# Pipelined attention and feed-forward layers with a routed top-1 expert gate

A Trainium2 kernel in raw Bass, and a series of changes to it. Each change is traced through the code, then its result is given.

The kernel runs L transformer layers over four batches as a software pipeline: slot n = 4 * l + j does attention for item n, the second normalisation for item n - 1 and the feed-forward product for item n - 2. Layers 0 and 1 are unrolled, layers 2 and 3 run in a Fori loop, and the remaining layers and two emptying slots are unrolled again. Beside the layers, gpsimd scatters the normalised tokens into sorted_x by expert, sp loads ten groups of four tiles into xs with their weights in wb, PE and DVE apply the experts, and sp stores ys to sorted_y. In the last layer gpsimd gathers the rows back into gate, and weigh scales them, the last batch in the first emptying slot. Every engine walks the same slots in its own program order, and counted semaphores order the engines and DMAs against each other.

## The inputs

The reference program's inputs, by name, type and shape:

~~~text
L0_attn_x: float32 [4, 1024, 128]
L0_attn_ln1_w: float32 [6, 128]
L0_attn_ln1_b: float32 [6, 128]
L0_attn_wq: float32 [6, 128, 128]
L0_attn_wk: float32 [6, 128, 128]
L0_attn_wv: float32 [6, 128, 128]
L0_attn_wo: float32 [6, 128, 128]
L0_attn_bo: float32 [6, 128]
L0_attn_ln2_w: float32 [6, 128]
L0_attn_ln2_b: float32 [6, 128]
L0_attn_w1: float32 [6, 128, 512]
L0_attn_w2: float32 [6, 512, 128]
L0_ffn_router_w: float32 [8, 128]
L0_ffn_router_b: float32 [8]
L0_ffn_expert_w: float32 [8, 128, 128]
L0_ffn_expert_b: float32 [8, 128]
~~~

## The kernel

This version passes the check below. Parts that the changes do not touch are left out, as marked.

~~~python
from contextlib import ExitStack
import concourse.bass as bass
from concourse import mybir
ALU = mybir.AluOpType
ACT = mybir.ActivationFunctionType
AX_X = mybir.AxisListType.X
F32 = mybir.dt.float32
F32R = mybir.dt.float32r
I32 = mybir.dt.int32
U32 = mybir.dt.uint32
BF16 = mybir.dt.bfloat16
EPS = 1e-5
SLOPE = 0.01
def build_program(nc, x_in, ln_params, wq, wk, wv, wo, bo, w1, w2, router_wT, router_b, expert_wT, expert_b, out):
    NBATCH, T, D = x_in.shape
    L = wq.shape[0]
    FF = w1.shape[2]
    E = router_wT.shape[1]
    H = 8
    DH = D // H
    P = 128
    NT = T // P
    HALF = T // 2
    NC = FF // P
    NF = 2 * NC
    assert NBATCH == 4 and D == P and NT == 8 and NC == 4 and E == 8
    with ExitStack() as ctx:
        def sb(name, shape, dt=F32):
            return ctx.enter_context(nc.sbuf_tensor(name, shape, dt))
        def ps(name, shape):
            return ctx.enter_context(nc.psum_tensor(name, shape, F32))
        def sem(name):
            return ctx.enter_context(nc.semaphore(name))
# ... lines 34 to 39 left out
        X = sb("X", [P, NBATCH, T])
        gate = sb("gate", [P, NBATCH, T])
        wq_all = sb("wq_all", [P, L, D])
        wk_all = sb("wk_all", [P, L, D])
# ... lines 44 to 87 left out
        xn2_hi = sb("xn2_hi", [P, T], F32R)
        xn2_lo = sb("xn2_lo", [P, T], F32R)
        hsl = sb("hsl", [P, 2, HALF])
        hid = sb("hid", [P, NC, HALF])
        last_hi = sb("last_hi", [P, T], F32R)
        last_lo = sb("last_lo", [P, T], F32R)
        rwT = sb("rwT", [P, E])
        rb_bc = sb("rb_bc", [P, E])
        lg = sb("lg", [P, NT, E])
        lmax = sb("lmax", [P, NT])
        eq = sb("eq", [P, NT, E])
        lmax2 = sb("lmax2", [P, NT])
        le = sb("le", [P, NT, E])
        lsum = sb("lsum", [P, NT])
        TT = NBATCH * NT
        SLOTS = TT + E
        GROUP = 4
        NGROUP = SLOTS // GROUP
        LOOPED = (2, 4)
        top_weight = sb("top_weight", [P, TT])
        onehot = sb("onehot", [P, TT, E], BF16)
        earlier = sb("earlier", [P, P], BF16)
        earlier_f = sb("earlier_f", [P, P])
        every = sb("every", [P, P], BF16)
        ones256 = sb("ones256", [P, TT * E])
        tile_row = sb("tile_row", [P, SLOTS], I32)
        tile_row_f = sb("tile_row_f", [P, SLOTS])
        in_tile = sb("in_tile", [P, E, TT])
        running = sb("running", [P, E, TT])
        count = sb("count", [P, E])
        count_neg = sb("count_neg", [P, E], I32)
        pad_int = sb("pad_int", [P, E], I32)
        pad = sb("pad", [P, E])
        pad_run = sb("pad_run", [P, E])
        pad_before = sb("pad_before", [P, E])
        first_row = sb("first_row", [P, E])
        place = sb("place", [P, TT, E])
        row = sb("row", [P, TT])
        row_index = sb("row_index", [P, TT], U32)
        begun = sb("begun", [P, SLOTS, E])
        tile_expert_f = sb("tile_expert_f", [P, SLOTS])
        tile_expert = sb("tile_expert", [P, SLOTS], I32)
        expert_all = sb("expert_all", [P, E, 2 * D])
        zeros = sb("zeros", [P, T])
        xs = sb("xs", [P, GROUP, D])
        xsT = sb("xsT", [P, GROUP * P])
        wb = sb("wb", [P, GROUP, 2 * D])
        ys = sb("ys", [P, GROUP, D])
        sorted_x = nc.dram_tensor("sorted_x", [SLOTS * P, D], F32).ap()
        sorted_y = nc.dram_tensor("sorted_y", [SLOTS * P, D], F32).ap()
        expert_rows = nc.dram_tensor("expert_rows", [E, P, 2 * D], F32).ap()
        WARM_UP = 64
        def expert_tokens(b):
            return hid[:, 2 * (b % 2):2 * (b % 2) + 2, :].rearrange("p c t -> p (c t)")
        def turned_in(l, j):
            if isinstance(l, int):
                g = 3 * (l - 2) + j + 1
                return g if 0 <= g < NGROUP and j < 3 and 4 * l + j >= 6 else None
            return 3 * l + (j - 5) if j < 3 else None
        def applied_in(l, j):
            return turned_in(l, j - 1) if j >= 1 else None
        S = {}
        def sig(name):
            if name not in S:
                S[name] = sem(name)
            return S[name]
        def wait(eng, name, value):
            if isinstance(value, int) and value <= 0:
                return
            eng.wait_ge(sig(name), value)
        def parts(f):
            if isinstance(f, int) and f == 4 * L - 1:
                return last_hi[:, :], last_lo[:, :]
            return xn2_hi[:, :], xn2_lo[:, :]
        def emptying(n, k):
            return isinstance(n, int) and n == 4 * L + k
        def tile(a, t):
            return a[:, t * P:(t + 1) * P]
        def by_head(a):
            return a.rearrange("p (g d) -> p g d", d=DH)
        def over_head(a):
            return a.unsqueeze(2).broadcast_to([P, NT * H, DH])
        def xb(a, b, lo=0, n=T):
            if isinstance(b, int):
                return a[:, b, lo:lo + n]
            return a[:, :, :].rearrange("p b t -> p (b t)")[:, bass.ds(b * T + lo, n)]
        def of_layer(a, l, lo, n):
            flat = a[:, :, :, :].rearrange("p l c d -> p (l c d)") if len(a.shape) == 4 \
                else a[:, :, :].rearrange("p l d -> p (l d)")
            w = flat.shape[1] // L
            if isinstance(l, int):
                return flat[:, l * w + lo:l * w + lo + n]
            return flat[:, bass.ds(l * w + lo, n)]
        def param(k, l):
            if isinstance(l, int):
                return lnp[:, k, l:l + 1]
            return lnp[:, k, bass.ds(l, 1)]
        def slots(eng, slot):
            for j in range(4):
                slot(0, j)
            for j in range(4):
                slot(1, j)
            with eng.Fori(*LOOPED) as l:
                for j in range(4):
                    slot(l, j)
            for l in range(LOOPED[1], L):
                for j in range(4):
                    slot(l, j)
            for j in range(2):
                slot(L, j)
        def items(l, j):
            def there(lag):
                if isinstance(l, int):
                    n = 4 * l + j - lag
                    return 0 <= n < 4 * L
                return True
            return (there(0), l), (there(1), l if j >= 1 else l - 1), (there(2), l if j >= 2 else l - 1)
        def norm1_next(l, j):
            n = 4 * l + j
            return not isinstance(n, int) or n + 1 < 4 * L
        block = ctx.enter_context(nc.Block())
        @block.sync
        def _(sp):
            sp.dma_start(xraw[:, 0, :], x_in[0].rearrange("(p t) d -> p (t d)", p=P)) \
                .then_inc(sig("x_first_loaded"), 16)
            for b in range(1, NBATCH):
                sp.dma_start(xraw[:, b, :], x_in[b].rearrange("(p t) d -> p (t d)", p=P)) \
                    .then_inc(sig("x_loaded"), 16)
            for l in range(L):
                sp.dma_start(wk_all[:, l, :], wk[l]).then_inc(sig("attn_loaded"), 16)
                sp.dma_start(wq_all[:, l, :], wq[l]).then_inc(sig("attn_loaded"), 16)
                sp.dma_start(wv_all[:, l, :], wv[l]).then_inc(sig("attn_loaded"), 16)
                sp.dma_start(wo_all[:, l, :], wo[l]).then_inc(sig("attn_loaded"), 16)
                sp.dma_start(w1_all[:, l, :], w1[l]).then_inc(sig("ffn_loaded"), 16)
                sp.dma_start(w2_all[:, l, :, :], w2[l].rearrange("(p c) d -> p c d", c=NC)) \
                    .then_inc(sig("ffn_loaded"), 16)
            sp.dma_start(expert_all[:, :, 0:D], expert_wT).then_inc(sig("expert_loaded"), 16)
            sp.dma_start(expert_all[:, :, D:2 * D],
                         expert_b.rearrange("(a e) d -> a e d", a=1).broadcast_to([P, E, D])) \
                .then_inc(sig("expert_loaded"), 16)
            sp.wait_ge(sig("zeros_ready"), 1)
            rows = sorted_x.rearrange("(p r) d -> p (r d)", p=P)
            for k in range(SLOTS // NT):
                sp.dma_start(rows[:, k * T:(k + 1) * T], zeros[:, :]).then_inc(sig("rows_zeroed"), 16)
            sp.wait_ge(sig("expert_loaded"), 32)
            sp.dma_start(expert_rows.rearrange("e p c -> p e c"), expert_all[:, :, :]) \
                .then_inc(sig("sorted_rows_out"), 16)
            def rows_of(a, g):
                a = a.rearrange("(g s p) d -> p g s d", s=GROUP, p=P)
                a = a[:, g:g + 1, :, :] if isinstance(g, int) else a[:, bass.ds(g, 1), :, :]
                return a.rearrange("p g s d -> p (g s) d")
            def slot(l, j):
                g = applied_in(l, j)
                if g is not None:
                    sp.wait_ge(sig("ys_ready"), g + 1)
                    sp.dma_start(rows_of(sorted_y, g), ys[:, :, :]).then_inc(sig("sorted_rows_out"), 16)
                g = turned_in(l, j)
                if g is not None:
                    sp.dma_start(xs[:, :, :], rows_of(sorted_x, g)).then_inc(sig("sorted_loaded"), 16)
                    for k in range(GROUP):
                        at = tile_expert[0:1, g * GROUP + k:g * GROUP + k + 1] if isinstance(g, int)                             else tile_expert[0:1, bass.ds(g * GROUP + k, 1)]
                        e = sp.value_load(at, min_val=0, max_val=E - 1)
                        sp.dma_start(wb[:, k, :], expert_rows[bass.ds(e, 1), :, :].rearrange("a p c -> p (a c)"))                             .then_inc(sig("sorted_loaded"), 16)
            sp.wait_ge(sig("sorted_rows_out"), 16)
            sp.wait_ge(sig("scattered"), 16 * TT)
            sp.wait_ge(sig("tile_expert_ready"), 1)
            slots(sp, slot)
            for b in range(NBATCH - 1):
                sp.wait_ge(sig("out_ready"), b + 1)
# ... lines 257 to 265 left out
        def _(pe):
            def transposes(dst, src):
                for t in range(NT):
                    last = nc.tensor.transpose(tile(dst, t), tile(src, t), ident[:, :])
                return last
            def split_product(dst, hi_w, lo_w, hi_x, lo_x):
                nc.tensor.matmul(dst, hi_w, hi_x, start=True, stop=False)
                nc.tensor.matmul(dst, lo_w, hi_x, start=False, stop=False)
                return nc.tensor.matmul(dst, hi_w, lo_x, start=False, stop=True)
            def normalised_tiles(b):
                pe.wait_ge(sig("x0_ready"), b + 1)
                wait(pe, "xn0T_ready", b)
                transposes(psH[:, :, :].rearrange("p a t -> p (a t)"), X[:, b, :]).then_inc(sig("t0_done"), 1)
            def logits(b):
                pe.wait_ge(sig("router_loaded"), 32)
                pe.wait_ge(sig("xn0T_ready"), b + 1)
                wait(pe, "lg_ready", b)
                for t in range(NT):
                    lo = (b * NT + t) * E
                    last = nc.tensor.matmul(psY[:, lo:lo + E], tile(expert_tokens(b), t), rwT[:, :],
                                            start=True, stop=True)
                last.then_inc(sig("logits_done"), 1)
            def ranks():
                pe.wait_ge(sig("onehot_ready"), NBATCH)
                pe.wait_ge(sig("earlier_ready"), 1)
                pe.wait_ge(sig("ones_ready"), 1)
                chosen = onehot[:, :, :].rearrange("p t e -> p (t e)")
                nc.tensor.matmul(psY[:, 0:TT * E], earlier[:, :], chosen, start=True, stop=True)
                nc.tensor.matmul(psY[:, TT * E:2 * TT * E], every[:, :], chosen, start=True, stop=True) \
                    .then_inc(sig("ranks_done"), 1)
            def route_step(n, i):
                if n == 0 and i in (1, 3, 6):
                    normalised_tiles((1, 3, 6).index(i))
                if n == 0 and i in (2, 4, 7):
                    logits((2, 4, 7).index(i))
                if n == 1 and i == 0:
                    normalised_tiles(3)
                if n == 1 and i == 1:
                    logits(3)
                if n == 1 and i == 6:
                    ranks()
            def turn_rows(g):
                pe.wait_ge(sig("sorted_loaded"), 16 * (GROUP + 1) * (g + 1))
                for k in range(GROUP):
                    last = nc.tensor.transpose(psS[:, k * P:(k + 1) * P], xs[:, k, :], ident[:, :])
                last.then_inc(sig("xs_turned"), 1)
            def apply_expert(g):
                pe.wait_ge(sig("xsT_ready"), g + 1)
                for k in range(GROUP):
                    last = nc.tensor.matmul(psS[:, k * P:(k + 1) * P], tile(xsT, k), wb[:, k, 0:D], start=True, stop=True)
                last.then_inc(sig("ys_done"), 1)
# ... lines 317 to 319 left out
            def w1_step(f, i):
                half, c = i // NC, i % NC
                if isinstance(f, int) and f == 0 and i < 2:
                    pe.wait_ge(sig("xn0T_ready"), NBATCH)
                if c == 0:
                    pe.wait_ge(sig("xn2_lo_ready"), 2 * f + half + 1)
                wait(pe, "hid_ready", NF * f + i - 1)
                cols = slice(half * HALF, (half + 1) * HALF)
                hi, lo = parts(f)
                split_product(psH[:, i % 2, :], w1_hi[:, c, :], w1_lo[:, c, :], hi[:, cols], lo[:, cols]) \
                    .then_inc(sig("h_done"), 1)
            def w2_step(f, l, i):
                c = i % NC
                pe.wait_ge(sig("hid_ready"), NF * f + i + 1)
                if isinstance(f, int) and f == 0 and i == 0:
                    pe.wait_ge(sig("row_ready"), 1)
                if c == 0:
                    wait(pe, "y_added", 2 * f + i // NC)
                for t in range(4):
                    last = nc.tensor.matmul(tile(psY, t), tile(hid[:, i % NC, :], t), of_layer(w2_all, l, c * D, D),
                                            start=(c == 0 and t == 0), stop=(c == NC - 1), skip_group_check=True)
                if c == NC - 1:
                    last.then_inc(sig("y_done"), 1)
            def norm2_transposes(n, attn):
                if attn:
                    wait(pe, "xh2_ready", NT * n)
                    pe.wait_ge(sig("qsmT_ready"), n + 1)
                else:
                    pe.wait_ge(sig("xh2_ready"), NT * (n - 1) + 4)
                    pe.wait_ge(sig("xh2b_ready"), 1)
                transposes(psT, xh2).then_inc(sig("t2_done"), 1)
            def slot(l, j):
                (attn, _), (norm2, _), (ffn, lf) = items(l, j)
                n = 4 * l + j
                f = n - 2
                def ffn_step(i):
                    if ffn:
# ... lines 357 to 360 left out
                        if i >= 2:
                            w2_step(f, lf, i - 2)
                    elif attn:
                        route_step(n, i)
                    if i == 2 and applied_in(l, j) is not None:
                        apply_expert(applied_in(l, j))
                    if i == 8 and turned_in(l, j) is not None:
                        turn_rows(turned_in(l, j))
                ffn_step(0)
# ... lines 370 to 398 left out
                if attn:
                    pe.wait_ge(sig("expkT_ready"), n + 1)
                    wait(pe, "mix_ready", n)
                    if applied_in(l, j) is not None:
                        pe.wait_ge(sig("ys_ready"), applied_in(l, j) + 1)
                    pe.wait_ge(sig("bias_ready"), l + 1)
# ... lines 405 to 446 left out
            transposes(psT, xh1[:, 0, :]).then_inc(sig("t1_done"), 1)
            slots(pe, slot)
        @block.scalar
        def _(act):
# ... lines 451 to 455 left out
            def normalise_input(b):
                act.wait_ge(sig("in_shift"), b + 1)
                for t in range(NT):
                    last = nc.scalar.activation(xb(X, b, t * P, P), xb(xraw, b, t * P, P), ACT.Identity,
                                                bias=shift[:, 2 + b % 2, t:t + 1], scale=rstd[:, 2 + b % 2, t:t + 1])
                last.then_inc(sig("x0_ready"), 1)
            def feature_major(b):
                act.wait_ge(sig("t0_done"), b + 1)
                wait(act, "logits_done", b - 1)
                nc.scalar.activation(expert_tokens(b), psH[:, :, :].rearrange("p a t -> p (a t)"), ACT.Copy) \
                    .then_inc(sig("xn0T_ready"), 1)
            def router_exponentials(b):
                act.wait_ge(sig("lsub_ready"), b + 1)
                nc.scalar.activation(le[:, :, :], lg[:, :, :], ACT.Exp).then_inc(sig("lexp_ready"), 1)
# ... lines 470 to 482 left out
            def rows_by_feature(g):
                act.wait_ge(sig("xs_turned"), g + 1)
                nc.scalar.activation(xsT[:, :], psS[:, :], ACT.Copy).then_inc(sig("xsT_ready"), 1)
# ... lines 486 to 492 left out
            def silu(b):
                act.wait_ge(sig("weighted"), b + 1)
                nc.scalar.activation(gate[:, b, :], gate[:, b, :], ACT.Silu).then_inc(sig("gate_ready"), 1)
            def slot(l, j):
                (attn, _), (norm2, _), (ffn, _) = items(l, j)
                n = 4 * l + j
                f = n - 2
                def slope(i):
                    if ffn:
                        act.wait_ge(sig("h_done"), NF * f + i + 1)
                        nc.scalar.activation(hsl[:, i % 2, :], psH[:, i % 2, :], ACT.Copy, scale=SLOPE) \
                            .then_inc(sig("hsl_ready"), 1)
                    elif attn:
                        route_step(n, i)
                def normalise(norm, tiles):
                    if not (norm2, norm1_next(l, j))[norm == 0]:
                        return
# ... lines 510 to 521 left out
                def feature_major_norm2():
                    act.wait_ge(sig("t2_done"), n)
                    wait(act, "xn2_lo_ready", 2 * (n - 1))
                    if j == 1:
                        act.wait_ge(sig("ln2_staged"), l + 1)
                    nc.scalar.activation(xn2[:, :], psT[:, :], ACT.Identity, bias=lns[:, 3:4], scale=lns[:, 2:3]) \
                        .then_inc(sig("xn2_ready"), 1)
# ... lines 529 to 578 left out
        def _(dve):
            def tile_statistics(norm, name, src, tiles=range(NT)):
                for t in tiles:
                    last = nc.vector.bn_stats(st[:, norm, t, :], src(t))
                last.then_inc(sig(name + "_st"), 1)
# ... lines 584 to 597 left out
            def input_statistics(b, half):
                tile_statistics(2 + b % 2, "in", lambda t: xb(xraw, b, t * P, P), range(4 * half, 4 * half + 4))
            def input_variances(b):
                wait(dve, "x0_ready", b - 1)
                token_statistics(2 + b % 2, "in", 2 * b + 2, b + 1)
# ... lines 603 to 627 left out
            def top_weights(b):
                dve.wait_ge(sig("lexp_ready"), b + 1)
                nc.vector.tensor_reduce(lsum[:, :], le[:, :, :], AX_X, ALU.add).then_inc(sig("lsum_ready"), 1)
                dve.wait_ge(sig("lsum_ready"), b + 1)
                nc.vector.reciprocal(top_weight[:, b * NT:(b + 1) * NT], lsum[:, :]).then_inc(sig("top_weight_ready"), 1)
            def places():
                def after(step):
                    dve.wait_ge(sig("place_step"), step)
                def whole(a):
                    return a[:, :, :].rearrange("p a b -> p (a b)")
# ... lines 638 to 681 left out
                nc.vector.tensor_tensor(place[:, :, :], place[:, :, :], onehot[:, :, :], ALU.mult) \
                    .then_inc(sig("place_step"), 1)
                nc.vector.tensor_tensor(begun[:, :, :], tile_row_f[:, :].unsqueeze(2).broadcast_to([P, SLOTS, E]),
                                        first_row[:, :].unsqueeze(1).broadcast_to([P, SLOTS, E]), ALU.is_ge) \
                    .then_inc(sig("place_step"), 1)
                after(16)
# ... lines 688 to 691 left out
                nc.vector.tensor_copy(row_index[:, :], row[:, :]).then_inc(sig("row_ready"), 1)
                nc.vector.tensor_scalar(tile_expert[:, :], tile_expert_f[:, :], -1.0, None, ALU.add) \
                    .then_inc(sig("tile_expert_ready"), 1)
            def route_step(n, i):
                if n == 0 and i in (2, 4, 6):
                    route((2, 4, 6).index(i))
                if n == 0 and i in (3, 5, 7):
                    top_weights((3, 5, 7).index(i))
                if n == 1 and i == 1:
                    route(3)
                if n == 1 and i == 2:
                    top_weights(3)
                if n == 1 and i == 6:
                    places()
            def expert_bias(g):
                dve.wait_ge(sig("ys_done"), g + 1)
                dve.wait_ge(sig("sorted_rows_out"), 16 * (g + 1))
                nc.vector.tensor_tensor(ys[:, :, :], psS[:, :].rearrange("p (k d) -> p k d", d=D), wb[:, :, D:2 * D],
                                        ALU.add).then_inc(sig("ys_ready"), 1)
            def normalise_rest(item, batch, par):
                dve.wait_ge(sig("ln1_shift"), item + 1)
                wait(dve, "g_done", item - 1)
                for t in range(4, 8):
                    last = nc.vector.tensor_scalar(tile(xh1[:, par, :], t), xb(X, batch, t * P, P),
                                                   rstd[:, 0, t:t + 1], shift[:, 0, t:t + 1], ALU.mult, ALU.add)
                last.then_inc(sig("xh1b_ready"), 1)
            def norm1_half(batch, half):
                tile_statistics(0, "ln1", lambda t: xb(X, batch, t * P, P), range(4 * half, 4 * half + 4))
            dve.wait_ge(sig("x_first_loaded"), 16)
            input_statistics(0, 0)
# ... lines 722 to 749 left out
            def stage_w1(l):
                wait(dve, "h_done", NF * (4 * l))
                nc.vector.tensor_copy(w1_hi[:, :, :],
                                      of_layer(w1_all, l, 0, FF).rearrange("p (m c) -> p c m", c=NC)) \
                    .then_inc(sig("w1_hi_ready"), 1)
            def add_y(f, batch, half):
                dve.wait_ge(sig("y_done"), 2 * f + half + 1)
                nc.vector.tensor_tensor(xb(X, batch, half * HALF, HALF), xb(X, batch, half * HALF, HALF), psY[:, :],
                                        ALU.add).then_inc(sig("y_added"), 1)
            def gated(b, half=None):
                cols = slice(0, T) if half is None else slice(half * HALF, (half + 1) * HALF)
                dve.wait_ge(sig("gate_ready"), b + 1)
                dve.wait_ge(sig("y_added"), 2 * (4 * L - NBATCH + b) + (2 if half is None else half + 1))
                nc.vector.tensor_tensor(gate[:, b, cols], gate[:, b, cols], X[:, b, cols], ALU.mult) \
                    .then_inc(sig("gated"), 1)
                if half is not None:
                    dve.wait_ge(sig("gated"), NBATCH + half)
                    nc.vector.tensor_tensor(xraw[:, b, cols], xraw[:, b, cols], gate[:, b, cols], ALU.add) \
                        .then_inc(sig("last_out_ready"), 1)
            def slot(l, j):
# ... lines 770 to 775 left out
                def leaky(i):
                    if ffn:
                        dve.wait_ge(sig("hsl_ready"), NF * f + i + 1)
                        nc.vector.tensor_tensor(hid[:, i % NC, :], psH[:, i % 2, :], hsl[:, i % 2, :], ALU.max) \
                            .then_inc(sig("hid_ready"), 1)
                    elif attn:
                        route_step(n, i)
                def high_part(f):
                    dve.wait_ge(sig("xn2_ready"), f + 1)
                    nc.vector.tensor_copy(parts(f)[0], xn2[:, :]).then_inc(sig("xn2_hi_ready"), 1)
# ... lines 786 to 802 left out
                if norm2:
                    if isinstance(n, int) and n < NBATCH:
                        dve.wait_ge(sig("t0_done"), n)
                        dve.wait_ge(sig("xn_kept"), n + 1)
                    dve.wait_ge(sig("attn_done"), n)
                    nc.vector.tensor_tensor(xb(X, nbatch), xb(X, nbatch), psM[:, :], ALU.add) \
                        .then_inc(sig("x1_added"), 1)
                last_ffn = 4 * l + j - 3
                if not isinstance(last_ffn, int) or last_ffn >= 0:
                    add_y(last_ffn, (j - 3) % 4, 1)
                if emptying(n, 0):
                    leaky(0)
                if norm2:
                    dve.wait_ge(sig("x1_added"), n)
                    tile_statistics(1, "ln2", lambda t: xb(X, nbatch, t * P, P))
                if ffn and not emptying(n, 1):
                    leaky(1 if emptying(n, 0) else 0)
                if norm2:
                    wait(dve, "ln2_shift", n - 1)
# ... lines 822 to 834 left out
                leaky(2)
                if applied_in(l, j) is not None:
                    expert_bias(applied_in(l, j))
                if emptying(n, 1):
# ... lines 839 to 853 left out
                if norm1_next(l, j):
                    if isinstance(n, int) and n + 1 < NBATCH:
                        dve.wait_ge(sig("x0_ready"), n + 2)
                    wait(dve, "y_added", 2 * (n - 3) + 2)
# ... lines 858 to 860 left out
                if emptying(n, 0):
                    dve.wait_ge(sig("ln2_shift"), n)
                    wait(dve, "t2_done", n - 1)
                    for t in range(4, 8):
                        last = nc.vector.tensor_scalar(tile(xh2, t), xb(X, nbatch, t * P, P),
                                                       rstd[:, 1, t:t + 1], shift[:, 1, t:t + 1], ALU.mult, ALU.add)
                    last.then_inc(sig("xh2b_ready"), 1)
# ... lines 868 to 875 left out
                if attn:
# ... lines 877 to 879 left out
                    dve.wait_ge(sig("g_done"), n + 1)
                    nc.vector.tensor_scalar(gT[:, :], psS[:, 0:D], lns[:, 0:1], None, ALU.mult) \
                        .then_inc(sig("gT_ready"), 1)
                if emptying(n, 0):
# ... lines 884 to 896 left out
                if emptying(n, 0):
                    high_part(n - 1)
                leaky(6)
                if attn:
                    dve.wait_ge(sig("mix_done"), n + 1)
                    dve.wait_ge(sig("krec_ready"), n + 1)
                    nc.vector.scalar_tensor_tensor(mix[:, :], psS[:, 0:D], krec[:, 0:1], bias_row[:, :],
                                                   ALU.mult, ALU.add).then_inc(sig("mix_ready"), 1)
                if norm1_next(l, j):
                    normalise_rest(n + 1, (j + 1) % 4, (j + 1) % 2)
                leaky(7)
                if not isinstance(n, int) or n + 2 < 4 * L:
                    if isinstance(n, int) and n + 2 < NBATCH:
                        dve.wait_ge(sig("x0_ready"), n + 3)
                    wait(dve, "y_added", 2 * (n - 2) + 1)
                    norm1_half((j + 2) % 4, 0)
                if emptying(n, 1):
                    gated(NBATCH - 1, 0)
                if attn and j == (0 if isinstance(n, int) and n < 4 else 1):
                    stage_w1(l)
            dve.wait_ge(sig("param_loaded"), 16 * 2)
            dve.wait_ge(sig("attn_loaded"), 16 * 4 * L)
            dve.wait_ge(sig("ffn_loaded"), 16 * 2 * L)
            norm1_half(1, 0)
            slots(dve, slot)
            add_y(4 * L - 1, 3, 1)
            gated(NBATCH - 1, 1)
        @block.gpsimd
        def _(pool):
            nc.gpsimd.memset(ident[:, :], 0.0).then_inc(sig("const_ready"), 1)
            nc.gpsimd.memset(head_mask[:, :], 1.0).then_inc(sig("const_ready"), 1)
            nc.gpsimd.memset(minus_half[:, :], -0.5).then_inc(sig("const_ready"), 1)
            nc.gpsimd.memset(zeros[:, :], 0.0).then_inc(sig("zeros_ready"), 1)
            nc.gpsimd.memset(earlier_f[:, :], 1.0).then_inc(sig("earlier_f_ready"), 1)
            pool.wait_ge(sig("const_ready"), 3)
            nc.gpsimd.affine_select(out=ident[:, :], in_=ident[:, :], compare_op=ALU.not_equal, fill=1.0, base=0,
                                    pattern=[[-1, P]], channel_multiplier=1).then_inc(sig("const_ready"), 1)
            by = head_mask[:, :].rearrange("p (g d) -> p g d", d=DH)
            nc.gpsimd.affine_select(out=by, in_=by, compare_op=ALU.is_ge, fill=0.0, base=0,
                                    pattern=[[-DH, H], [0, DH]], channel_multiplier=1) \
                .then_inc(sig("mask_step"), 1)
            pool.wait_ge(sig("mask_step"), 1)
            nc.gpsimd.affine_select(out=by, in_=by, compare_op=ALU.is_ge, fill=0.0, base=DH - 1,
                                    pattern=[[DH, H], [0, DH]], channel_multiplier=-1) \
                .then_inc(sig("mask_ready"), 1)
            for e in range(E):
                nc.gpsimd.memset(rank[:, e:e + 1], float(E - e)).then_inc(sig("rank_ready"), 1)
            pool.wait_ge(sig("earlier_f_ready"), 1)
            nc.gpsimd.affine_select(out=earlier_f[:, :], in_=earlier_f[:, :], compare_op=ALU.is_ge, fill=0.0, base=-1,
                                    pattern=[[1, P]], channel_multiplier=-1).then_inc(sig("earlier_f_ready"), 1)
            nc.gpsimd.iota(tile_row[:, :], pattern=[[P, SLOTS]], base=0, channel_multiplier=0) \
                .then_inc(sig("tile_row_ready"), 1)
            def reciprocal_deviations(norm, name, count):
                pool.wait_ge(sig(name + "_var"), count)
                nc.gpsimd.tensor_tensor(rstd[:, norm, :], veps[:, norm, :], minus_half[:, :], ALU.pow) \
                    .then_inc(sig(name + "_rstd"), 1)
                pool.wait_ge(sig(name + "_rstd"), count)
                nc.gpsimd.tensor_tensor(shift[:, norm, :], negmean[:, norm, :], rstd[:, norm, :], ALU.mult) \
                    .then_inc(sig(name + "_shift"), 1)
            def keep_normalised(b):
                pool.wait_ge(sig("x0_ready"), b + 1)
                nc.gpsimd.tensor_copy(gate[:, b, :], X[:, b, :]).then_inc(sig("xn_kept"), 1)
            def scatter(tiles):
                pool.wait_ge(sig("row_ready"), 1)
                pool.wait_ge(sig("xn_kept"), NBATCH)
                pool.wait_ge(sig("rows_zeroed"), 16 * (SLOTS // NT))
                for u in tiles:
                    nc.gpsimd.indirect_dma_start(sorted_x, bass.IndirectOffsetOnAxis(row_index[:, u:u + 1], 0),
                                                 xb(gate, u // NT, (u % NT) * P, P), None) \
                        .then_inc(sig("scattered"), 16)
            def gather(tiles):
                pool.wait_ge(sig("sorted_rows_out"), 16 * (NGROUP + 1))
                for u in tiles:
                    nc.gpsimd.indirect_dma_start(xb(gate, u // NT, (u % NT) * P, P), None, sorted_y,
                                                 bass.IndirectOffsetOnAxis(row_index[:, u:u + 1], 0)) \
                        .then_inc(sig(f"gathered_{u // NT}"), 16)
            def weigh(b):
                pool.wait_ge(sig(f"gathered_{b}"), 16 * NT)
                pool.wait_ge(sig("top_weight_ready"), NBATCH)
                by_tile = gate[:, b, :].rearrange("p (t d) -> p t d", d=D)
                nc.gpsimd.tensor_tensor(by_tile, by_tile,
                                        top_weight[:, b * NT:(b + 1) * NT].unsqueeze(2).broadcast_to([P, NT, D]),
                                        ALU.mult).then_inc(sig("weighted"), 1)
            def split_w1(l):
                pool.wait_ge(sig("w1_hi_ready"), l + 1)
                nc.gpsimd.tensor_tensor(w1_lo[:, :, :],
                                        of_layer(w1_all, l, 0, FF).rearrange("p (m c) -> p c m", c=NC),
                                        w1_hi[:, :, :].bitcast(F32), ALU.subtract).then_inc(sig("w1_staged"), 1)
            def slot(l, j):
                (attn, _), (norm2, _), (ffn, _) = items(l, j)
                n = 4 * l + j
                f = n - 2
                def low_part(f):
                    pool.wait_ge(sig("xn2_hi_ready"), f + 1)
                    hi, lo = parts(f)
                    for h in range(2):
                        cols = slice(h * HALF, (h + 1) * HALF)
                        nc.gpsimd.tensor_tensor(lo[:, cols], xn2[:, cols], hi[:, cols].bitcast(F32),
                                                ALU.subtract).then_inc(sig("xn2_lo_ready"), 1)
                def move_rows(first, end):
                    if isinstance(n, int) and 1 <= n <= 4:
                        if n > 1:
                            scatter(range(NT * (n - 1) + first, NT * (n - 1) + end))
                        elif first == 6:
                            scatter(range(0, NT))
                    if isinstance(n, int) and 4 * L - 4 <= n < 4 * L:
                        gather(range(NT * j + first, NT * j + end))
                if ffn and not emptying(n, 1):
                    low_part(f)
                move_rows(0, 2)
                if norm2:
                    wait(pool, "xh2_ready", NT * (n - 1))
                    reciprocal_deviations(1, "ln2", n)
                move_rows(2, 6)
                if emptying(n, 0):
                    low_part(n - 1)
                if norm1_next(l, j):
                    pool.wait_ge(sig("xh1a_ready"), 4 * (n + 1))
                    pool.wait_ge(sig("xh1b_ready"), n + 1)
                    reciprocal_deviations(0, "ln1", n + 2)
                if attn:
                    pool.wait_ge(sig("qrec_ready"), n + 1)
                    wait(pool, "tq_done", n)
                    nc.gpsimd.tensor_tensor(by_head(qsm[:, :]), by_head(qe[:, :]), over_head(qrec[:, :]), ALU.mult) \
                        .then_inc(sig("qsm_ready"), 1)
                if isinstance(n, int) and n == 0:
                    keep_normalised(2)
                    keep_normalised(3)
                move_rows(6, 8)
                if attn and isinstance(n, int) and n > 4 * L - 4:
                    weigh(j - 1)
                if emptying(n, 0):
                    weigh(NBATCH - 1)
                if attn and j == (0 if isinstance(n, int) and n < 4 else 1):
                    split_w1(l)
            reciprocal_deviations(2, "in", 1)
            reciprocal_deviations(3, "in", 2)
            reciprocal_deviations(0, "ln1", 1)
            reciprocal_deviations(2, "in", 3)
            keep_normalised(0)
            keep_normalised(1)
            reciprocal_deviations(3, "in", 4)
            slots(pool, slot)
            for b in range(NBATCH - 1):
                pool.wait_ge(sig("gated"), b + 1)
                nc.gpsimd.tensor_tensor(xraw[:, b, :], xraw[:, b, :], gate[:, b, :], ALU.add) \
                    .then_inc(sig("out_ready"), 1)
_OUTS = [((4, 1024, 128), 'float32')]
def kernel(**inputs):
    import numpy as _np
    import concourse.bacc as _bacc
    from concourse import mybir as _mybir
# ... lines 1049 to 1060 left out
    for name, value in laid_out.items():
        value = _np.ascontiguousarray(value)
        arrays[f"in_{name}_dram"] = value
        args.append(nc.dram_tensor(f"in_{name}_dram", value.shape, _mybir.dt.from_np(value.dtype),
                                   kind="ExternalInput").ap())
    for i, (shape, dtype) in enumerate(_OUTS):
        dt = _mybir.dt.from_np(_np.dtype(dtype))
        args.append(nc.dram_tensor(f"out_{i}_dram", shape, dt, kind="ExternalOutput").ap())
# ... lines 1069 to 1072 left out
~~~

## The check

Each version is built for the chip and then run in the instruction-level simulator with its race detector on. The run must end, and the outputs must be finite and agree with the reference within bounds. A version can fail by a data race (a PSUM bank conflict among them), a semaphore race, a deadlock, NaN or inf, wrong values, a read of memory that it has not written, or a refusal by the build. The simulator fills memory that was never written with NaN and refuses most reads of bytes that still belong to an earlier tile.

## Change 1, to the kernel above

~~~diff
--- before.py
+++ after.py
@@ -103,7 +103,7 @@
         SLOTS = TT + E
         GROUP = 4
         NGROUP = SLOTS // GROUP
-        LOOPED = (2, 4)
+        LOOPED = (1, 4)
         top_weight = sb("top_weight", [P, TT])
         onehot = sb("onehot", [P, TT, E], BF16)
         earlier = sb("earlier", [P, P], BF16)
@@ -141,9 +141,8 @@
             return hid[:, 2 * (b % 2):2 * (b % 2) + 2, :].rearrange("p c t -> p (c t)")
         def turned_in(l, j):
             if isinstance(l, int):
-                g = 3 * (l - 2) + j + 1
-                return g if 0 <= g < NGROUP and j < 3 and 4 * l + j >= 6 else None
-            return 3 * l + (j - 5) if j < 3 else None
+                return 3 * (l - 1) + j if l >= 1 and j < 3 and 3 * (l - 1) + j < NGROUP else None
+            return 3 * l + (j - 3) if j < 3 else None
         def applied_in(l, j):
             return turned_in(l, j - 1) if j >= 1 else None
         S = {}
@@ -185,8 +184,6 @@
         def slots(eng, slot):
             for j in range(4):
                 slot(0, j)
-            for j in range(4):
-                slot(1, j)
             with eng.Fori(*LOOPED) as l:
                 for j in range(4):
                     slot(l, j)
@@ -227,7 +224,7 @@
                 .then_inc(sig("expert_loaded"), 16)
             sp.wait_ge(sig("zeros_ready"), 1)
             rows = sorted_x.rearrange("(p r) d -> p (r d)", p=P)
-            for k in range(SLOTS // NT):
+            for k in range(GROUP):
                 sp.dma_start(rows[:, k * T:(k + 1) * T], zeros[:, :]).then_inc(sig("rows_zeroed"), 16)
             sp.wait_ge(sig("expert_loaded"), 32)
             sp.dma_start(expert_rows.rearrange("e p c -> p e c"), expert_all[:, :, :]) \
@@ -912,7 +909,7 @@
                     norm1_half((j + 2) % 4, 0)
                 if emptying(n, 1):
                     gated(NBATCH - 1, 0)
-                if attn and j == (0 if isinstance(n, int) and n < 4 else 1):
+                if attn and j == (0 if isinstance(n, int) else 1):
                     stage_w1(l)
             dve.wait_ge(sig("param_loaded"), 16 * 2)
             dve.wait_ge(sig("attn_loaded"), 16 * 4 * L)
@@ -959,19 +956,20 @@
             def scatter(tiles):
                 pool.wait_ge(sig("row_ready"), 1)
                 pool.wait_ge(sig("xn_kept"), NBATCH)
-                pool.wait_ge(sig("rows_zeroed"), 16 * (SLOTS // NT))
+                pool.wait_ge(sig("rows_zeroed"), 16 * GROUP)
                 for u in tiles:
                     nc.gpsimd.indirect_dma_start(sorted_x, bass.IndirectOffsetOnAxis(row_index[:, u:u + 1], 0),
                                                  xb(gate, u // NT, (u % NT) * P, P), None) \
                         .then_inc(sig("scattered"), 16)
-            def gather(tiles):
+            def gather(b):
                 pool.wait_ge(sig("sorted_rows_out"), 16 * (NGROUP + 1))
-                for u in tiles:
-                    nc.gpsimd.indirect_dma_start(xb(gate, u // NT, (u % NT) * P, P), None, sorted_y,
+                for t in range(NT):
+                    u = b * NT + t
+                    nc.gpsimd.indirect_dma_start(xb(gate, b, t * P, P), None, sorted_y,
                                                  bass.IndirectOffsetOnAxis(row_index[:, u:u + 1], 0)) \
-                        .then_inc(sig(f"gathered_{u // NT}"), 16)
+                        .then_inc(sig("gathered"), 16)
             def weigh(b):
-                pool.wait_ge(sig(f"gathered_{b}"), 16 * NT)
+                pool.wait_ge(sig("gathered"), 16 * NT * (b + 1))
                 pool.wait_ge(sig("top_weight_ready"), NBATCH)
                 by_tile = gate[:, b, :].rearrange("p (t d) -> p t d", d=D)
                 nc.gpsimd.tensor_tensor(by_tile, by_tile,
@@ -993,21 +991,11 @@
                         cols = slice(h * HALF, (h + 1) * HALF)
                         nc.gpsimd.tensor_tensor(lo[:, cols], xn2[:, cols], hi[:, cols].bitcast(F32),
                                                 ALU.subtract).then_inc(sig("xn2_lo_ready"), 1)
-                def move_rows(first, end):
-                    if isinstance(n, int) and 1 <= n <= 4:
-                        if n > 1:
-                            scatter(range(NT * (n - 1) + first, NT * (n - 1) + end))
-                        elif first == 6:
-                            scatter(range(0, NT))
-                    if isinstance(n, int) and 4 * L - 4 <= n < 4 * L:
-                        gather(range(NT * j + first, NT * j + end))
                 if ffn and not emptying(n, 1):
                     low_part(f)
-                move_rows(0, 2)
                 if norm2:
                     wait(pool, "xh2_ready", NT * (n - 1))
                     reciprocal_deviations(1, "ln2", n)
-                move_rows(2, 6)
                 if emptying(n, 0):
                     low_part(n - 1)
                 if norm1_next(l, j):
@@ -1022,12 +1010,15 @@
                 if isinstance(n, int) and n == 0:
                     keep_normalised(2)
                     keep_normalised(3)
-                move_rows(6, 8)
-                if attn and isinstance(n, int) and n > 4 * L - 4:
-                    weigh(j - 1)
+                if isinstance(n, int) and 1 <= n <= 3:
+                    scatter((range(0, 8), range(8, 20), range(20, TT))[n - 1])
+                if attn and isinstance(l, int) and l == L - 1:
+                    if j > 0:
+                        weigh(j - 1)
+                    gather(j)
                 if emptying(n, 0):
                     weigh(NBATCH - 1)
-                if attn and j == (0 if isinstance(n, int) and n < 4 else 1):
+                if attn and j == (0 if isinstance(n, int) else 1):
                     split_w1(l)
             reciprocal_deviations(2, "in", 1)
             reciprocal_deviations(3, "in", 2)
~~~

The change loops layer 1 too, shifts turned_in earlier, regroups scatters and gathers, stages w1 at j == 0 in unrolled layers, and zeroes sorted_x in GROUP pieces. Two things are to be checked: whether the zeroed pieces and scatters cover every sorted_x row loaded into xs, and whether the h_done wait in stage_w1 can be met at j == 0 in every unrolled layer.

`sorted_x` has 40 * 128 = 5120 rows, and `rows` gives each partition 40 of them. Each zeroing DMA covers `T` = 1024 elements, or 8 rows, so `range(GROUP)` leaves the last 8 of every 40 rows unzeroed. The scatters write 32 * 128 = 4096 token rows. Each tile takes one expert's weights, so eight runs rounded up to whole tiles need at most 5112 rows, so at most 39 whole tiles. A tile without tokens remains, and any 128 consecutive rows hold at least 24 unzeroed ones.

`rows_of(sorted_x, g)` loads all 40 tiles over groups 0 to 9. The load of the first group holding an unwritten row reads NaN from `sorted_x`. Gathers use only rows named in `row_index`, so these rows' own results are unused, but the read itself is non-finite.

A second fault lies at layer 4, `j == 0`: `stage_w1` waits `h_done` 128, PE stops at 120 awaiting `xn2_lo_ready` 31, and gpsimd awaits `w1_hi_ready` 5 from DVE. The load of group 9 needs only `ys_ready` 9 from slot `(3, 3)`, so the NaN is met first.

Verdict: it produces NaN or inf.

Result: the version produced NaN or inf.

~~~text
NonfiniteError: sorted_x has 2560 nan elements, 3.90625%
~~~

## Change 2, to the kernel above

~~~diff
--- before.py
+++ after.py
@@ -103,7 +103,7 @@
         SLOTS = TT + E
         GROUP = 4
         NGROUP = SLOTS // GROUP
-        LOOPED = (2, 4)
+        LOOPED = (1, 4)
         top_weight = sb("top_weight", [P, TT])
         onehot = sb("onehot", [P, TT, E], BF16)
         earlier = sb("earlier", [P, P], BF16)
@@ -141,9 +141,8 @@
             return hid[:, 2 * (b % 2):2 * (b % 2) + 2, :].rearrange("p c t -> p (c t)")
         def turned_in(l, j):
             if isinstance(l, int):
-                g = 3 * (l - 2) + j + 1
-                return g if 0 <= g < NGROUP and j < 3 and 4 * l + j >= 6 else None
-            return 3 * l + (j - 5) if j < 3 else None
+                return 3 * (l - 1) + j if l >= 1 and j < 3 and 3 * (l - 1) + j < NGROUP else None
+            return 3 * l + (j - 3) if j < 3 else None
         def applied_in(l, j):
             return turned_in(l, j - 1) if j >= 1 else None
         S = {}
@@ -185,8 +184,6 @@
         def slots(eng, slot):
             for j in range(4):
                 slot(0, j)
-            for j in range(4):
-                slot(1, j)
             with eng.Fori(*LOOPED) as l:
                 for j in range(4):
                     slot(l, j)
@@ -964,14 +961,15 @@
                     nc.gpsimd.indirect_dma_start(sorted_x, bass.IndirectOffsetOnAxis(row_index[:, u:u + 1], 0),
                                                  xb(gate, u // NT, (u % NT) * P, P), None) \
                         .then_inc(sig("scattered"), 16)
-            def gather(tiles):
+            def gather(b):
                 pool.wait_ge(sig("sorted_rows_out"), 16 * (NGROUP + 1))
-                for u in tiles:
-                    nc.gpsimd.indirect_dma_start(xb(gate, u // NT, (u % NT) * P, P), None, sorted_y,
+                for t in range(NT):
+                    u = b * NT + t
+                    nc.gpsimd.indirect_dma_start(xb(gate, b, t * P, P), None, sorted_y,
                                                  bass.IndirectOffsetOnAxis(row_index[:, u:u + 1], 0)) \
-                        .then_inc(sig(f"gathered_{u // NT}"), 16)
+                        .then_inc(sig("gathered"), 16)
             def weigh(b):
-                pool.wait_ge(sig(f"gathered_{b}"), 16 * NT)
+                pool.wait_ge(sig("gathered"), 16 * NT * (b + 1))
                 pool.wait_ge(sig("top_weight_ready"), NBATCH)
                 by_tile = gate[:, b, :].rearrange("p (t d) -> p t d", d=D)
                 nc.gpsimd.tensor_tensor(by_tile, by_tile,
@@ -993,21 +991,11 @@
                         cols = slice(h * HALF, (h + 1) * HALF)
                         nc.gpsimd.tensor_tensor(lo[:, cols], xn2[:, cols], hi[:, cols].bitcast(F32),
                                                 ALU.subtract).then_inc(sig("xn2_lo_ready"), 1)
-                def move_rows(first, end):
-                    if isinstance(n, int) and 1 <= n <= 4:
-                        if n > 1:
-                            scatter(range(NT * (n - 1) + first, NT * (n - 1) + end))
-                        elif first == 6:
-                            scatter(range(0, NT))
-                    if isinstance(n, int) and 4 * L - 4 <= n < 4 * L:
-                        gather(range(NT * j + first, NT * j + end))
                 if ffn and not emptying(n, 1):
                     low_part(f)
-                move_rows(0, 2)
                 if norm2:
                     wait(pool, "xh2_ready", NT * (n - 1))
                     reciprocal_deviations(1, "ln2", n)
-                move_rows(2, 6)
                 if emptying(n, 0):
                     low_part(n - 1)
                 if norm1_next(l, j):
@@ -1022,12 +1010,15 @@
                 if isinstance(n, int) and n == 0:
                     keep_normalised(2)
                     keep_normalised(3)
-                move_rows(6, 8)
-                if attn and isinstance(n, int) and n > 4 * L - 4:
-                    weigh(j - 1)
+                if isinstance(n, int) and 1 <= n <= 3:
+                    scatter((range(0, 8), range(8, 20), range(20, TT))[n - 1])
+                if attn and isinstance(l, int) and l == L - 1:
+                    if j > 0:
+                        weigh(j - 1)
+                    gather(j)
                 if emptying(n, 0):
                     weigh(NBATCH - 1)
-                if attn and j == (0 if isinstance(n, int) and n < 4 else 1):
+                if attn and j == (0 if isinstance(n, int) and n == 0 else 1):
                     split_w1(l)
             reciprocal_deviations(2, "in", 1)
             reciprocal_deviations(3, "in", 2)
~~~

The change loops layer 1 too, shifts turned_in earlier, regroups scatters and gathers, counts all gathers on one gathered semaphore, and rewrites the condition on split_w1. Two things are to be checked: whether only gathers of batches up to b have been issued when weigh(b) waits on gathered, and whether split_w1 writes w1_lo and raises w1_staged exactly once per layer.

In slot `j` of layer `L - 1`, gpsimd runs `weigh(j - 1)` and only then `gather(j)`. When `weigh(b)` waits in slot `b + 1`, the gathers of batches 0 to `b` have been issued: 8 * (b + 1) DMAs, 128 * (b + 1) increments, exactly the count awaited. `weigh(3)` waits in slot `(L, 0)` for 512 of 512. Each wait needs every issued gather in full.

The `split_w1` condition is true at `n == 0` and again at `n == 1`, where `j == 1`, so layer 0 runs it twice and raises `w1_staged` twice; later layers run it once, at `j == 1`. The second run rewrites the same values from the same `w1_hi`. What protects PE is `w1_step`: item `f = 4 * l` waits for `xn2_lo_ready` 8 * l + 1, raised by `low_part` in slot `4 * l + 2`, behind every `split_w1(l)` on gpsimd. The Trainium skill's "GPSIMD Engine Reference" has each core finish its share before the next instruction, so that increment implies `w1_lo` is written. In the other direction, `stage_w1(l)` waits for `h_done` 32 * l before it permits an overwrite.

Verdict: it passes the check.

Result: the version passed the check.

## Change 3, on top of change 2

~~~diff
--- before.py
+++ after.py
@@ -1018,7 +1018,7 @@
                     gather(j)
                 if emptying(n, 0):
                     weigh(NBATCH - 1)
-                if attn and j == (0 if isinstance(n, int) and n == 0 else 1):
+                if attn and j == (0 if isinstance(n, int) and n < 4 else 1):
                     split_w1(l)
             reciprocal_deviations(2, "in", 1)
             reciprocal_deviations(3, "in", 2)
~~~

The change makes split_w1 run at j == 0 in unrolled slots with n < 4 and at j == 1 in all others. Two things are to be checked: whether each layer's split_w1 runs exactly once, so that w1_staged counts layers, and whether its w1_hi_ready wait keeps it from overwriting w1_lo while PE still reads the previous layer's.

In layer 0, `n` runs from 0 to 3 and the condition asks for `j == 0`, which holds only at `n == 0`. In looped layers 1 to 3 `n` is not an int, and from layer 4 on `n` is at least 16, so both ask for `j == 1`. The slots of layer `L` have `attn` false. Each layer therefore runs `split_w1` once, and `w1_staged` stands at `l + 1` after layer `l`.

`split_w1(l)` waits for `w1_hi_ready` at `l + 1`, which `stage_w1(l)` raises after `h_done` reaches 32 * l. That is the eighth product of item `4 * l - 1`, the last reader of the previous layer's `w1_lo`; matmuls complete in program order by the Trainium skill's page "TensorE: Matmul & The Clock Gate".

The waits can be met. Item `4 * l - 1` runs in slot `4 * l + 1`, where gpsimd issues its `low_part` before `split_w1(l)`. On DVE `leaky(7)`, which already implies that count of `h_done`, precedes `stage_w1(l)`. The new `w1_lo` is read from slot `4 * l + 2`, behind a later `low_part`.

Verdict: it passes the check.

Result: the version passed the check.
